# Moving the layer-1 context bias from the PE product into the GpSimd residual path, with a few jobs rescheduled

A Trainium2 kernel in raw Bass, reviewed for correctness before it was run.

## The reference

~~~python
import numpy as np
import jax
import jax.numpy as jnp
def _softmax(x, axis=-1):
    return jax.nn.softmax(x, axis=axis)
def _gelu(x):
    return jax.nn.gelu(x, approximate=True)
def _silu(x):
    return jax.nn.silu(x)
def _sigmoid(x):
    return jax.nn.sigmoid(x)
def _layernorm(x, axis=-1, eps=1e-05):
    m = jnp.mean(x, axis=axis, keepdims=True)
    v = jnp.var(x, axis=axis, keepdims=True)
    return (x - m) / jnp.sqrt(v + eps)
def _scatter_add(tgt, idx, src, axis=0):
    return tgt.at[idx].add(src)
def _segment_sum(src, seg, n):
    return jax.ops.segment_sum(src, seg, n)
kernel_name = 'mk_adj_seq_d2_adj_r2_1f9991'
def setup_inputs(seed: int=0):
    np.random.seed(seed)
    _w = jnp.asarray
    def _rec_inputs():
        import jax
        import jax.numpy as jnp
        _gk = jax.random.key(seed)
        x = 7.22e-05 + 1 * jax.random.normal(jax.random.fold_in(_gk, 1), (16, 512, 256), jnp.float32)
        _a = jax.random.bernoulli(jax.random.fold_in(_gk, 2), 0.0078125, (16, 512, 512))
        _a = jnp.logical_or(_a, jnp.swapaxes(_a, -1, -2))
        _a = jnp.logical_or(_a, jnp.eye(512, dtype=bool))
        adj = _a.astype(jnp.int32)
        return (x, adj)
    x, adj = _rec_inputs()
    def _L0_gnn_setup():
        import jax, jax.numpy as jnp
        import numpy as np
        B, N, E, FF, L = (8, 1024, 256, 128, 2)
        LN_EPS = 1e-05
        SCALE = float(np.sqrt(FF))
        def layer_norm(x, g, b):
            m = jnp.mean(x, axis=-1, keepdims=True)
            v = jnp.mean(jnp.square(x - m), axis=-1, keepdims=True)
            return (x - m) * jax.lax.rsqrt(v + LN_EPS) * g + b
        key = jax.random.key(seed)
        ks = jax.random.split(key, 9)
        s = 0.02
        node_fts = jax.random.normal(ks[0], (B, N, E), jnp.float32)
        rel_edges = jax.random.randint(ks[1], (B, N, N), 0, 2, jnp.int32)
        Wq = jax.random.normal(ks[2], (L, FF, E), jnp.float32) * s
        bq = jnp.zeros((L, FF), jnp.float32)
        Wk = jax.random.normal(ks[3], (L, FF, E), jnp.float32) * s
        bk = jnp.zeros((L, FF), jnp.float32)
        Wc = jax.random.normal(ks[4], (L, E, E), jnp.float32) * s
        ln_g = jnp.ones((L, E), jnp.float32)
        ln_b = jnp.zeros((L, E), jnp.float32)
        return {'node_fts': node_fts, 'rel_edges': rel_edges, 'Wq': Wq, 'bq': bq, 'Wk': Wk, 'bk': bk, 'Wc': Wc, 'ln_g': ln_g, 'ln_b': ln_b}
    _L0_gnn_all = _L0_gnn_setup()
    _L0_gnn_in = {k: v for k, v in _L0_gnn_all.items() if k in ('Wq', 'bq', 'Wk', 'bk', 'Wc', 'ln_g', 'ln_b')}
    del _L0_gnn_all
    def _L1_gnn_setup():
        import jax, jax.numpy as jnp
        import numpy as np
        B, N, D, H = (4, 1024, 256, 8)
        HD = D // H
        EPS = 1e-05
        key = jax.random.key(seed)
        ks = jax.random.split(key, 12)
        x = jax.random.normal(ks[0], (B, N, D), dtype=jnp.float32)
        adj = jax.random.randint(ks[1], (B, N, N), 0, 2, dtype=jnp.int32)
        adj = jnp.maximum(adj, jnp.eye(N, dtype=jnp.int32)[None, :, :])
        s = 1.0 / np.sqrt(D)
        Wq = jax.random.uniform(ks[2], (D, D), jnp.float32, -s, s)
        bq = jnp.zeros((D,), jnp.float32)
        Wk = jax.random.uniform(ks[3], (D, D), jnp.float32, -s, s)
        bk = jnp.zeros((D,), jnp.float32)
        Wv = jax.random.uniform(ks[4], (D, D), jnp.float32, -s, s)
        bv = jnp.zeros((D,), jnp.float32)
        Wo = jax.random.uniform(ks[5], (D, D), jnp.float32, -s, s)
        bo = jnp.zeros((D,), jnp.float32)
        gamma = jnp.ones((D,), jnp.float32)
        beta = jnp.zeros((D,), jnp.float32)
        return {'x': x, 'adj': adj, 'Wq': Wq, 'bq': bq, 'Wk': Wk, 'bk': bk, 'Wv': Wv, 'bv': bv, 'Wo': Wo, 'bo': bo, 'gamma': gamma, 'beta': beta}
    _L1_gnn_all = _L1_gnn_setup()
    _L1_gnn_in = {k: v for k, v in _L1_gnn_all.items() if k in ('Wq', 'bq', 'Wk', 'bk', 'Wv', 'bv', 'Wo', 'bo', 'gamma', 'beta')}
    del _L1_gnn_all
    return {'x': x, 'adj': adj, 'L0_gnn_Wq': _L0_gnn_in['Wq'], 'L0_gnn_bq': _L0_gnn_in['bq'], 'L0_gnn_Wk': _L0_gnn_in['Wk'], 'L0_gnn_bk': _L0_gnn_in['bk'], 'L0_gnn_Wc': _L0_gnn_in['Wc'], 'L0_gnn_ln_g': _L0_gnn_in['ln_g'], 'L0_gnn_ln_b': _L0_gnn_in['ln_b'], 'L1_gnn_Wq': _L1_gnn_in['Wq'], 'L1_gnn_bq': _L1_gnn_in['bq'], 'L1_gnn_Wk': _L1_gnn_in['Wk'], 'L1_gnn_bk': _L1_gnn_in['bk'], 'L1_gnn_Wv': _L1_gnn_in['Wv'], 'L1_gnn_bv': _L1_gnn_in['bv'], 'L1_gnn_Wo': _L1_gnn_in['Wo'], 'L1_gnn_bo': _L1_gnn_in['bo'], 'L1_gnn_gamma': _L1_gnn_in['gamma'], 'L1_gnn_beta': _L1_gnn_in['beta']}
def reference(x, adj, L0_gnn_Wq, L0_gnn_bq, L0_gnn_Wk, L0_gnn_bk, L0_gnn_Wc, L0_gnn_ln_g, L0_gnn_ln_b, L1_gnn_Wq, L1_gnn_bq, L1_gnn_Wk, L1_gnn_bk, L1_gnn_Wv, L1_gnn_bv, L1_gnn_Wo, L1_gnn_bo, L1_gnn_gamma, L1_gnn_beta):
    import jax
    import jax.numpy as jnp
    def _L0_gnn_ref(node_fts, rel_edges, Wq, bq, Wk, bk, Wc, ln_g, ln_b):
        import jax, jax.numpy as jnp
        import numpy as np
        B, N, E, FF, L = (8, 1024, 256, 128, 2)
        LN_EPS = 1e-05
        SCALE = float(np.sqrt(FF))
        def layer_norm(x, g, b):
            m = jnp.mean(x, axis=-1, keepdims=True)
            v = jnp.mean(jnp.square(x - m), axis=-1, keepdims=True)
            return (x - m) * jax.lax.rsqrt(v + LN_EPS) * g + b
        x = node_fts
        mask = rel_edges == 0
        for k in range(L):
            q = jnp.einsum('bnd,fd->bnf', x, Wq[k]) + bq[k]
            kk = jnp.einsum('bnd,fd->bnf', x, Wk[k]) + bk[k]
            scores = jnp.einsum('bof,bif->boi', q, kk) / SCALE
            scores = jnp.where(mask, -10000000000.0, scores)
            attn = jax.nn.softmax(scores, axis=2)
            attn = jnp.where(mask, 0.0, attn)
            ctx = jnp.einsum('boi,bid->bod', attn, x)
            ctx = jnp.einsum('bnd,ed->bne', ctx, Wc[k])
            x = layer_norm(x + ctx, ln_g[k], ln_b[k])
        return x
    def _L1_gnn_ref(x, adj, Wq, bq, Wk, bk, Wv, bv, Wo, bo, gamma, beta):
        import jax, jax.numpy as jnp
        import numpy as np
        B, N, D, H = (4, 1024, 256, 8)
        HD = D // H
        EPS = 1e-05
        b, n, d = x.shape
        scale = 1.0 / np.sqrt(HD).astype(np.float32)
        q = (x @ Wq + bq).reshape(b, n, H, HD)
        k = (x @ Wk + bk).reshape(b, n, H, HD)
        v = (x @ Wv + bv).reshape(b, n, H, HD)
        scores = jnp.einsum('bnhd,bmhd->bhnm', q, k) * scale
        mask = (adj == 0)[:, None, :, :]
        scores = jnp.where(mask, jnp.float32(-jnp.inf), scores)
        attn = jax.nn.softmax(scores, axis=-1)
        h = jnp.einsum('bhnm,bmhd->bnhd', attn, v).reshape(b, n, d)
        h = h @ Wo + bo
        y = h + x
        mu = jnp.mean(y, axis=-1, keepdims=True)
        var = jnp.mean(jnp.square(y - mu), axis=-1, keepdims=True)
        return (y - mu) * jax.lax.rsqrt(var + EPS) * gamma + beta
    x = _L0_gnn_ref(x, adj, L0_gnn_Wq, L0_gnn_bq, L0_gnn_Wk, L0_gnn_bk, L0_gnn_Wc, L0_gnn_ln_g, L0_gnn_ln_b)
    x = _L1_gnn_ref(x, adj, L1_gnn_Wq, L1_gnn_bq, L1_gnn_Wk, L1_gnn_bk, L1_gnn_Wv, L1_gnn_bv, L1_gnn_Wo, L1_gnn_bo, L1_gnn_gamma, L1_gnn_beta)
    return x
_drawn_inputs = setup_inputs
def setup_inputs(seed=0):
    import zlib
    import numpy as np
    out = dict(_drawn_inputs(seed))
    spreads = {'L0_gnn_bq': (0.0, 0.8),
     'L0_gnn_bk': (0.0, 0.8),
     'L0_gnn_ln_g': (1.0, 0.2),
     'L0_gnn_ln_b': (0.0, 0.1),
     'L1_gnn_bq': (0.0, 0.8),
     'L1_gnn_bk': (0.0, 0.8),
     'L1_gnn_bv': (0.0, 0.1),
     'L1_gnn_bo': (0.0, 0.1),
     'L1_gnn_gamma': (1.0, 0.2),
     'L1_gnn_beta': (0.0, 0.1)}
    factors = {'L0_gnn_Wq': 3.66, 'L0_gnn_Wk': 3.491}
    for name, (base, spread) in spreads.items():
        noise = np.random.default_rng([zlib.crc32(name.encode()), seed]).standard_normal(out[name].shape)
        drawn = base * np.exp(spread * noise) if base else spread * noise
        out[name] = jnp.asarray(drawn.astype(out[name].dtype))
    for name, factor in factors.items():
        out[name] = (out[name] * factor).astype(out[name].dtype)
    return out
~~~

## The kernel before

This version passed the check below.

Parts that the change does not touch are left out, as marked.

~~~python
from contextlib import ExitStack
import concourse.bass as bass
from concourse import mybir
P = 128
NB, N, D = 16, 512, 256
F = 128
H, HD = 8, 32
NT = N // P
DC = D // P
LN_EPS = 1e-5
L0_SCALE = float(F) ** -0.5 / 256
L1_SCALE = float(HD) ** -0.5 / 256
MASKED = -1e33
UP = 16.0
NONE_LEFT = 1e28
SUM_FLOOR = 0.5
LOOP_SLOTS = [("H", 3, "i"), ("H", 4, "i"), ("H", 5, "i"), ("L", 0, "i+2"), ("H", 6, "i"), ("H", 7, "i"),
              ("H", 0, "i+1"), ("H", 1, "i+1"), ("H", 2, "i+1"), ("L", 1, "i+2")]
LOOPS = NB - 2
LOOP_TILES = len(LOOP_SLOTS) * NT
TAIL_SLOTS = [("H", h, "i") for h in range(3, 8)] + [("H", h, "i+1") for h in range(8)]
AHEAD = 4
PT_RING = 5
MASKS = 3
SBANKS = 3
LOOP_JOBS = [
# ... lines 27 to 31 left out
    ("XW", (2, 0), "i+2", 0, (8, 10)),
    ("QH", (1, 2), "i+1", 0, (12, 13)),
    ("AV", (0, 1), "i+2", 0, (14, 15, 16, 17)),
    ("V", (0, 2), "i+1", 0, (18, 37)),
    ("QH", (2, 0), "i+1", 1, (19, 21)),
    ("N", None, "i+2", 0, (18,)),
    ("R", None, "i", 1, (22,)),
    ("OG", (1, 2), "i", 1, (22, 24, 26)),
    ("QK", (0, 2), "i+2", 1, (27, 28)),
    ("M", None, "i+3", 0, (29,)),
    ("M", None, "i+3", 1, (32,)),
    ("XW", (1, 0), "i+2", 1, (30, 35)),
    ("WO", (0, 2), "i", 0, (32, 34)),
    ("AV", (1, 2), "i+2", 1, (38, 39, None, None)),
]
PRO_BLOCKS = [
    (3, [("L", 0, 0), ("L", 0, 1)],
     [("X", (0, 1), 0, 0), ("S", None, 0, 0), ("QK", (2, 0), 0, 0), ("XW", (1, 2), 0, 0)],
     [("D", None, 0, 0, (1,)),
      ("QK", (0, 1), 1, 0, (0, 0)),
# ... lines 52 to 82 left out
TAIL_JOBS = [
# ... lines 84 to 99 left out
PRO_TILES = NT * sum(len(slots) for _, slots, _, _ in PRO_BLOCKS)
PROMPT = {("QK", 1, 0, 0), ("QK", 1, 0, 1), ("W", 0, 1, 0), ("AV", 0, 0, 2), ("AV", 0, 0, 3), ("X", 0, 1, 0),
          ("X", 0, 1, 1), ("QK", 0, 1, 0), ("QK", 0, 1, 1), ("AV", 1, 0, 2), ("AV", 1, 0, 3), ("B", 0, 0, 0),
          ("W", 0, 1, 1), ("XW", 0, 1, 0)}
PARTS = {"AV": 4, "OG": 3, "R": 1, "N": 1, "S": 1, "B": 1, "Z": 1, "U": 1, "C": 1, "D": 1, "M": 1}
PRO_SLOTS = sum(len(slots) for _, slots, _, _ in PRO_BLOCKS)
LOOP_COPIES = [(), (3,), (3,), (), (3,), (), (1, 3), (3,), (), ()]
PRO_COPIES, TAIL_COPIES = [(3,)] * (PRO_SLOTS - 3) + [(1, 3)] * 3, [(3,)] * 5 + [(1, 3)] * 8
DVE_COPIES = PRO_COPIES + LOOP_COPIES * LOOPS + TAIL_COPIES
def graph_attention(nc, x, adj, l0, l1, out):
    fp32, fp16, bf16, i32 = mybir.dt.float32, mybir.dt.float16, mybir.dt.bfloat16, mybir.dt.int32
    ALU, ACT = mybir.AluOpType, mybir.ActivationFunctionType
    ALONG = mybir.AxisListType.X
# ... lines 113 to 116 left out
    with ctx:
        def sb(name, shape, dt=fp32):
            return ctx.enter_context(nc.sbuf_tensor(name, shape, dt))
        def sem(name):
            return ctx.enter_context(nc.semaphore(name))
        wq0 = sb("wq0", [P, 2, 2, DC, F], fp16)
        wk0 = sb("wk0", [P, 2, 2, DC, F], fp16)
        wc0 = sb("wc0", [P, 2, 2, DC, D], fp16)
        wq1 = sb("wq1", [P, 2, DC, D], fp16)
        wk1 = sb("wk1", [P, 2, DC, D], fp16)
        wv1 = sb("wv1", [P, 2, DC, D], fp16)
        wo1 = sb("wo1", [P, DC, D])
        wo_h = sb("wo_h", [P, 2, DC, D], fp16)
        bq0 = sb("bq0", [P, 2])
        bk0 = sb("bk0", [P, 2])
        bq1 = sb("bq1", [P, DC])
        bk1 = sb("bk1", [P, DC])
        gain_up = sb("gain_up", [P, 2, DC])
        gain_c = sb("gain_c", [P, 2, DC])
        shift_c = sb("shift_c", [P, 2, DC])
        bx1 = sb("bx1", [P, D], fp16)
        mean_64 = sb("mean_64", [P, P], fp16)
        bv1 = sb("bv1", [P, D])
        bv_wide = sb("bv_wide", [P, DC, P])
        gain = sb("gain", [P, 3, D])
        shift = sb("shift", [P, 3, D])
        ident = sb("ident", [P, P])
        minus_half = sb("minus_half", [P, NT])
        x0 = sb("x0", [P, NT, D])
        x1 = sb("x1", [P, NT, D])
        x2 = sb("x2", [P, NT, D])
        adj_t = sb("adj_t", [P, NT, N], i32)
        masks = [sb(f"mask{n}", [P, NT, N], bf16) for n in range(MASKS)]
        xs = sb("xs", [P, 2, DC, NT, P], fp16)
        ys = sb("ys", [P, 2, DC, NT, P], fp16)
        xt = sb("xt", [P, 2, 2, DC, N], fp16)
        qt0 = sb("qt0", [P, 2, N], fp16)
        kt0 = sb("kt0", [P, 2, N], fp16)
        xw = sb("xw", [P, 2, NT, D], fp16)
        pt_l = sb("pt_l", [P, 2, NT, N], fp16)
        y_l = sb("y_l", [P, NT, D])
        xt2 = sb("xt2", [P, 2, DC, N], fp16)
        parts = sb("parts", [P, DC, 4, N], fp16)
        stack = sb("stack", [P, H, 2, N], fp16)
        v1 = sb("v1", [P, 2, NT, D])
        pt_h = sb("pt_h", [P, PT_RING, NT, N])
        rb = sb("rb", [P, N])
        ot = sb("ot", [P, 2, N])
        ot_h = sb("ot_h", [P, 2, 2, N], fp16)
        y_f = sb("y_f", [P, NT, D])
        masked_s = sb("masked_s", [P, 4, N])
        probs = sb("probs", [P, 4, N])
        nm_l = sb("nm_l", [P, 2, NT])
        nm_h = sb("nm_h", [P, H, NT])
        sum_l = sb("sum_l", [P, 2, NT, 2])
        sum_h = sb("sum_h", [P, H, NT])
        some_l = sb("some_l", [P, NT])
        r_l = sb("r_l", [P, NT])
        r_h = sb("r_h", [P, 4, NT])
        r_wide = ot[:, 1].rearrange("p (t h d) -> p t h d", t=NT, h=4)
        stats = {s: sb(f"stats_{s}", [P, NT, 6]) for s in "LF"}
        moments = {s: sb(f"moments_{s}", [P, NT, 3]) for s in "LF"}
        minus_mean = {s: sb(f"minus_mean_{s}", [P, NT]) for s in "LF"}
        var_eps = {s: sb(f"var_eps_{s}", [P, NT]) for s in "LF"}
        rstd = {s: sb(f"rstd_{s}", [P, NT]) for s in "LF"}
        shift_wide = rb[:].rearrange("p (l c n) -> p l c n", l=2, c=DC)
        bo1 = ot[:, 1, 0:D]
# ... lines 184 to 187 left out
        raw, at = {}, 3 * NT * N
        for name, width in (("wq0", 2 * DC * F), ("wk0", 2 * DC * F), ("wc0", 2 * DC * D),
                            ("wq1", DC * D), ("wk1", DC * D), ("wv1", DC * D)):
            raw[name] = raw_flat[:, at:at + width]
            at += width
        ps_s = [ctx.enter_context(nc.psum_tensor(f"ps_s{n}", [P, N], fp32)) for n in range(SBANKS)]
        ps_t = [ctx.enter_context(nc.psum_tensor(f"ps_t{n}", [P, NT, P], fp32)) for n in range(2)]
        ps_j = [ctx.enter_context(nc.psum_tensor(f"ps_j{n}", [P, N], fp32)) for n in range(3)]
        bounce = nc.dram_tensor("bounce", [DC, 4, HD, 4, N], fp16).ap()
        weights_in = sem("weights_in")
        ident_zero, ident_in, half_in = sem("ident_zero"), sem("ident_in"), sem("half_in")
        mean_in, bo_added, bx1_hi = sem("mean_in"), sem("bo_added"), sem("bx1_hi")
        pt_lo_ready, xw_hi = sem("pt_lo_ready"), sem("xw_hi")
        x_in, x1_in, adj1_in = sem("x_in"), sem("x1_in"), sem("adj1_in")
        adj_in = [sem(f"adj_in{h}") for h in range(2)]
        mask_ready = sem("mask_ready")
        scores_done, masked, exps = sem("scores_done"), sem("masked"), sem("exps")
        transposed, copied_act, copied_dve = sem("transposed"), sem("copied_act"), sem("copied_dve")
        done = {j: sem(f"{j}_done") for j in
                ("QK", "AV", "XW", "Q", "K", "V", "O", "RB", "WO")}
        xs_hi, xs_ready, ys_hi, ys_ready = sem("xs_hi"), sem("xs_ready"), sem("ys_hi"), sem("ys_ready")
# ... lines 209 to 212 left out
        biases0_in, biases_in, bias0_ready = sem("biases0_in"), sem("biases_in"), sem("bias0_ready")
        bias_sums, bias_ready = sem("bias_sums"), sem("bias_ready")
        bias_added = sem("bias_added")
        head_sums, head_added, head_bias_ready = sem("head_sums"), sem("head_added"), sem("head_bias_ready")
# ... lines 217 to 241 left out
        FIRST = 2
# ... lines 243 to 245 left out
        N_BIASES_IN = 3
        N_WEIGHTS_IN = 2 + 2 * 3
# ... lines 248 to 253 left out
        def l_buffer(b, l):
            return 1 if isinstance(b, int) and (b, l) == (1, 0) else l
        def sums_buffer(b, l):
            return b if early(b, 2) else l
        def y_of(b, l):
# ... lines 259 to 300 left out
        def in_pairs(b):
            return b < NB - 1
        def early(count, n):
            return isinstance(count, int) and count < n
        def settle(eng):
            eng.sem_inc(waits_passed, 1)
        def program(walk):
# ... lines 308 to 330 left out
        class block:
            def __init__(self, q0, slots, pre=(), jobs=(), last=(), before=False, after=None, at=0, ahead=AHEAD, prev=None):
                self.q0, self.slots, self.before, self.after, self.at = q0, slots, before, after, at
                self.n, self.ahead, self.prev = len(slots) * NT, ahead, prev
# ... lines 335 to 379 left out
        PART_PAIRS = ((0, 0), (0, 1), (1, 0))
# ... lines 381 to 392 left out
        def _(sp):
            def load_adj(b, h):
                if not early(b, 2):
                    sp.wait_ge(mask_ready, 2 * (0 if early(b, 3) else b - 1) + h + 1)
                    settle(sp)
                sp.dma_start(adj_tile(b, h), adj_v[b][:, 2 * h:2 * h + 2]).then_inc(adj_loaded(b, h)[0], 16)
# ... lines 399 to 405 left out
            def load_x(b):
                if not early(b, 2):
                    sp.wait_ge(y_ready["L"], 2 * nth(0 if early(b, 3) else b - 1, 0) + 2)
                    settle(sp)
                sp.dma_start(x_tile(b)[:], x_v[b]).then_inc(x_loaded(b)[0], 16)
            def turn_x(b, l):
                L = nth(b, l)
# ... lines 413 to 459 left out
            for dst, src in ((bq0, l0["bq"]), (bk0, l0["bk"])):
                sp.dma_start(dst[:], src).then_inc(biases0_in, 16)
            load_x(1)
            load_adj(0, 0)
            load_adj(0, 1)
            for dst, src in ((gain_c[:].rearrange("p l c -> p (l c)"), l0["g_c"]),
                             (shift_c[:].rearrange("p l c -> p (l c)"), l0["b_c"])):
                sp.dma_start(dst, src).then_inc(weights1_in, 16)
            load_layer(1, weights1_in)
            for name, src in (("wq1", l1["Wq"]), ("wk1", l1["Wk"]), ("wv1", l1["Wv"])):
                load_raw(name, src, weights1_in)
            turn_x(1, 0)
            for dst, src in ((bq1, l1["bq"]), (bk1, l1["bk"])):
                sp.dma_start(dst[:], src).then_inc(biases_in, 16)
            sp.dma_start(bv1[:], l1["bv"].partition_broadcast(P)).then_inc(biases_in, 16)
            load_adj(1, 0)
# ... lines 476 to 504 left out
            stack_parts(1, i + 1, (q0 + 6) * NT)
            q0 = slots_before(LOOPS)
            turn_x2(LOOPS + 1)
            stack_parts(0, LOOPS + 1, (q0 + 1) * NT)
            stack_parts(1, LOOPS + 1, (q0 + 5) * NT)
            for t in range(NT):
                sp.wait_ge(last_rows, t + 1)
                sp.dma_start(out_v[NB - 1][:, t], y_f[:, t]).then_inc(last_stored, 16)
            sp.wait_ge(last_stored, 16 * NT)
        @blk.gpsimd
        def _(pool):
            pool.memset(ident[:], 1.0).then_inc(ident_zero, 1)
            pool.memset(minus_half[:], -0.5).then_inc(half_in, 1)
            pool.memset(sum_l[:, :, :, 1:2], SUM_FLOOR).then_inc(floors_in, 1)
            for s in "LF":
                pool.memset(moments[s][:, :, 2:3], LN_EPS).then_inc(floors_in, 1)
            pool.memset(mean_64[:], 1.0 / 64).then_inc(mean_in, 1)
            pool.wait_ge(ident_zero, 1)
            pool.affine_select(out=ident[:], in_=ident[:], compare_op=ALU.is_equal, fill=0.0, base=0,
                               pattern=[[-1, P]], channel_multiplier=1).then_inc(ident_in, 1)
            def rstd_of(s, c):
                pool.wait_ge(moments_ready[s], c + 1)
                pool.tensor_tensor(rstd[s][:], var_eps[s][:], minus_half[:], ALU.pow).then_inc(rstd_ready[s], 1)
            def gain_and_shift(s, c, y, norm, dst):
                g = gain[:, norm:norm + 1, :].to_broadcast([P, NT, D])
                h = shift[:, norm:norm + 1, :].to_broadcast([P, NT, D])
                pool.tensor_tensor(dst[:], y[:], g, ALU.mult).then_inc(gained[s], 1)
                pool.wait_ge(gained[s], c + 1)
                if norm == 1 and early(c, 3):
                    pool.wait_ge(shift_ready, 1)
                pool.tensor_tensor(dst[:], dst[:], h, ALU.add).then_inc(ln_done[s], 1)
            def split(src, dst, high, ready, n):
                src = src[:].rearrange("p t (c k) -> p c t k", c=DC)
                pool.tensor_copy(dst[:, 0], src).then_inc(high, 1)
                if ready is not None:
                    pool.wait_ge(high, n + 1)
                    pool.tensor_tensor(dst[:, 1], src, dst[:, 0], ALU.subtract).then_inc(ready, 1)
            def split_x(b):
                pool.wait_ge(*x_loaded(b))
                settle(pool)
                if not early(b, 2):
                    pool.wait_ge(xt_in, 16 * dma_turn(b - 1, 0))
                    settle(pool)
                split(x_tile(b), xs, xs_hi, xs_ready, b - 1)
            def split_y(b, l):
                rstd_of("L", nth(b, l))
                pool.wait_ge(normed["L"], nth(b, l) + 1)
                settle(pool)
                if b == 0:
                    return
                if b > 1:
                    pool.wait_ge(xt2_in, 16 * (b - 1))
                    settle(pool)
                if l == 1:
                    pool.wait_ge(xt_in, 16 * dma_turn(b, 1))
                    settle(pool)
                split(y_of(b, l), ys, ys_hi, ys_ready, dma_turn(b, l) - 1)
            def layer_norm_l0(b, l, dst):
                split_y(b, l)
                gain_and_shift("L", nth(b, l), y_l, l, dst)
            def low_weights(n, m):
                full, part, width = split_weights[n][m]
                up = y_f[:].rearrange("p t d -> p (t d)")[:, m % 2 * DC * D:m % 2 * DC * D + DC * width]
                pool.wait_ge(scaled, 1)
                pool.wait_ge(weights_hi, 3 + (3 * (n - 1) + m + 1) * DC)
                settle(pool)
                for c in range(DC):
                    at = slice(c * width, (c + 1) * width)
                    last = pool.tensor_scalar(up[:, at], full[:, at], gain_up[:, n - 1, c:c + 1], None, ALU.mult)
                last.then_inc(weights_up, 1)
                pool.wait_ge(weights_up, 1 if n == 1 else m + 2)
                pool.tensor_tensor(part(1), up, part(0), ALU.subtract).then_inc(low_weights_ready, 1)
            def split_wo():
                pool.tensor_scalar(wo1[:], wo1[:], UP, None, ALU.mult).then_inc(wo_up, 1)
                pool.wait_ge(wo_up, 1)
                pool.tensor_copy(wo_h[:, 0], wo1[:]).then_inc(wo_hi, 1)
                pool.wait_ge(wo_hi, 1)
                pool.tensor_tensor(wo_h[:, 1], wo1[:], wo_h[:, 0], ALU.subtract).then_inc(wo_ready, 1)
            def split_o(b, g):
                pool.wait_ge(ot_ready, FIRST + 2 * b + g + 1)
                settle(pool)
# ... lines 586 to 589 left out
                pool.wait_ge(ot_hi, 2 * b + g + 1)
                pool.tensor_tensor(ot_h[:, 1, g], ot[:, g], ot_h[:, 0, g], ALU.subtract).then_inc(ot_lo, 1)
            def residual(b):
                pool.wait_ge(ln_done["L"], 2 * NB if isinstance(b, int) and b == NB - 1 else 2 * b + 3)
                settle(pool)
                pool.tensor_copy(y_f[:], x2[:]).then_inc(xres_ready, 1)
            def finish(b):
                rstd_of("F", b)
                pool.wait_ge(rstd_ready["F"], b + 1)
                settle(pool)
                for t in range(NT):
                    last = pool.tensor_scalar(y_f[:, t], y_f[:, t], minus_mean["F"][:, t:t + 1],
                                              rstd["F"][:, t:t + 1], ALU.add, ALU.mult)
                last.then_inc(normed["F"], 1)
                pool.wait_ge(normed["F"], b + 1)
                gain_and_shift("F", b, y_f, 2, y_f)
                pool.wait_ge(ln_done["F"], b + 1)
                pool.dma_start(out_v[b], y_f[:]).then_inc(out_stored, 16)
                pool.wait_ge(out_stored, 16 * (b + 1))
            split_x(1)
            pool.wait_ge(weights_in, 16 * N_WEIGHTS_IN)
            split_wo()
            pool.tensor_tensor(shift[:, 1], shift[:, 1], bo1, ALU.add).then_inc(bo_added, 1)
            pool.wait_ge(bo_added, 1)
            split_y(0, 0)
            pool.wait_ge(weights_ready, 1)
            low_weights(1, 2)
            gain_and_shift("L", nth(0, 0), y_l, 0, x1)
            low_weights(2, 0)
            low_weights(2, 1)
            split_y(1, 0)
            low_weights(2, 2)
            pool.wait_ge(low_weights_ready, 4)
            pool.tensor_tensor(y_f[:], y_turn, gain[:, 0:1, :].to_broadcast([P, NT, D]), ALU.mult)\
                .then_inc(gained["L"], 1)
            split_y(0, 1)
            pool.wait_ge(y_ready["L"], 2 * nth(0, 1) + 2)
            settle(pool)
            pool.wait_ge(gained["L"], nth(1, 0) + 1)
            pool.tensor_tensor(x1[:], y_f[:], shift[:, 0:1, :].to_broadcast([P, NT, D]), ALU.add)\
                .then_inc(ln_done["L"], 1)
            pool.tensor_tensor(x2[:], y_l[:], gain[:, 1:2, :].to_broadcast([P, NT, D]), ALU.mult)\
                .then_inc(gained["L"], 1)
            split_x(2)
            pool.wait_ge(gained["L"], nth(0, 1) + 1)
            pool.wait_ge(shift_ready, 1)
            pool.tensor_tensor(x2[:], x2[:], shift[:, 1:2, :].to_broadcast([P, NT, D]), ALU.add)\
                .then_inc(ln_done["L"], 1)
            for i in range(LOOPS - 1):
                residual(i)
                layer_norm_l0(i + 1, 1, x2)
                split_o(i, 0)
                layer_norm_l0(i + 2, 0, x1)
                split_x(i + 3)
                split_o(i, 1)
                finish(i)
            residual(LOOPS - 1)
            layer_norm_l0(LOOPS, 1, x2)
            split_o(LOOPS - 1, 0)
            layer_norm_l0(LOOPS + 1, 0, x1)
            split_o(LOOPS - 1, 1)
            finish(LOOPS - 1)
            residual(NB - 2)
            layer_norm_l0(NB - 1, 1, x2)
            split_o(NB - 2, 0)
            split_o(NB - 2, 1)
            finish(NB - 2)
            residual(NB - 1)
            rstd_of("F", NB - 1)
        @blk.tensor
        def _(pe):
            def bank(index, occupants):
                for name, b, l, half in occupants:
                    if name == "B":
                        pe.wait_ge(bias_ready, 1)
                    if name == "Z":
                        pe.wait_ge(head_bias_ready, 1)
# ... lines 667 to 687 left out
            def scores(q, r, kind, n, b, pos):
# ... lines 689 to 701 left out
                else:
                    if r == 0 and n % 4 == 0:
                        pe.wait_ge(stacked[n // 4], 16 * 8 * (b + 1))
                    pe.matmul(dst, stack[:, n, 0, r * P:(r + 1) * P], stack[:, n, 1, :],
                              start=True, stop=True).then_inc(scores_done, 1)
            def split_product(dst, lhs, rhs, chunks=DC, more=False):
                terms = [(a, c, e) for e in range(chunks) for a, c in PART_PAIRS]
                for n, (a, c, e) in enumerate(terms):
# ... lines 710 to 722 left out
            def job(name, banks, b, l, half, before, blk_):
                L = nth(b, l)
# ... lines 725 to 784 left out
                if name == "AV":
                    r = half
                    pe.wait_ge(pt_lo_ready, NT * L + r + 1)
                    if r == 0:
                        pe.wait_ge(xw_ready, 2 * L + 2)
                    out_bank = bank(banks[r // 2], before if r % 2 == 0 else ())
                    at = (r % 2) * D
                    last = split_product(out_bank[:, at:at + D], lambda a, t: pt_l[:, a, t, r * P:(r + 1) * P],
                                         lambda a, t: xw[:, a, t], NT)
                    last.then_inc(done["AV"], 1)
                if name == "XW":
                    wait_xt(pe, b, l)
                    out_bank = bank(banks[half], before)
                    if early(L, 1):
                        pe.wait_ge(weights0_ready, 3)
                    if early(b, 1) and l == 1:
                        pe.wait_ge(bias_ready, 1)
                        pe.wait_ge(low_weights_ready, 1)
                    for t in range(2):
                        at = (2 * half + t) * P
                        last = split_product(out_bank[:, t * D:(t + 1) * D], lambda a, c: xt[:, l_buffer(b, l), a, c, at:at + P],
                                             lambda a, c: wc0[:, a, l, c], more=l == 1)
                        if l == 1:
                            last = pe.matmul(out_bank[:, t * D:(t + 1) * D], mean_64[:], bx1[:],
                                             start=False, stop=True)
                    last.then_inc(done["XW"], 1)
                if name == "QH":
                    wait_xt2(pe, b)
                    if early(b, 1) and half == 0:
                        pe.wait_ge(weights_in, 16 * N_WEIGHTS_IN)
                        pe.wait_ge(low_weights_ready, 4)
                    out_bank = bank(banks[half], before)
                    w = (wq1, wk1)[half]
                    last = split_product(out_bank[:], lambda a, c: w[:, a, c, l * P:(l + 1) * P],
                                         lambda a, c: xt2[:, a, c])
                    last.then_inc(done["QK"[half]], 1)
                if name == "V":
                    wait_xt2(pe, b)
                    out_bank = bank(banks[half], before)
                    for t in range(2):
                        at = (2 * half + t) * P
# ... lines 826 to 868 left out
            def walk(b_):
                for j in b_.pre:
                    job(*j, b_)
                for k in range(b_.n):
# ... lines 873 to 875 left out
                            scores(*t)
                        ahead = []
                    transposes(*b_.tile(k), b_.tile(k - 2))
                    for t in ahead:
                        scores(*t)
                    for j in b_.jobs.get(k, ()):
                        job(*j, b_)
            pe.sem_inc(done["RB"], FIRST)
            pe.wait_ge(ident_in, 1)
            pe.wait_ge(mean_in, 1)
            program(walk)
        @blk.scalar
        def _(act):
            def exp(q, r, kind, n, b, pos):
                tile = NT * q + r
                act.wait_ge(masked, tile + 1)
                if not early(tile, 4):
                    act.wait_ge(transposed, tile - 3)
                nm, total = (nm_l, sum_l[:, :, :, 0]) if kind == "L" else (nm_h, sum_h)
                n = sums_buffer(b, n) if kind == "L" else n
                act.activation(probs[:, r], masked_s[:, r], ACT.Exp, bias=nm[:, n, r:r + 1], scale=-1.0,
                               accum_out=total[:, n, r:r + 1]).then_inc(exps, 1)
            def copy_tile(q, r, kind, n, b, pos):
                act.wait_ge(transposed, NT * q + r + 1)
                dst = (pt_l[:, 0] if kind == "L" else pt_of(b, n))[:, :, r * P:(r + 1) * P]
                act.activation(dst, ps_t[r % 2][:], ACT.Copy).then_inc(copied_act, 1)
            def job(name, banks, b, l, half, before, blk_):
                L = nth(b, l)
                if name == "S":
                    act.wait_ge(weights0_in, 16 * N_WEIGHTS0_IN)
                    for full, part, _ in split_weights[0]:
                        act.activation(part(0), full, ACT.Copy, scale=UP).then_inc(weights_hi, 1)
                    act.wait_ge(bias0_ready, 1)
                if name == "W" and half == 0:
# ... lines 910 to 927 left out
                if name == "QK":
                    act.wait_ge(done["QK"], 2 * L + half + 1)
                    dst, bias = q_and_k(b, l)[half], (bq0, bk0)[half]
                    if early(b, 1) and l == 1:
                        act.wait_ge(bias_ready, 1)
                    act.activation(dst[:, 0], bank, ACT.Identity, bias=bias[:, l:l + 1]).then_inc(qk_hi, 1)
                if name == "XW":
                    act.wait_ge(done["XW"], 2 * L + half + 1)
# ... lines 936 to 938 left out
                if name == "V":
                    act.wait_ge(done["V"], 2 * b + half + 1)
                    act.activation(v1[:, b % 2, 2 * half:2 * half + 2].rearrange("p t d -> p (t d)"), bank, ACT.Copy,
                                   scale=1 / UP).then_inc(v_ready, 1)
                if name == "QH":
                    act.wait_ge(done["QK"[half]], DC * b + l + 1)
# ... lines 945 to 965 left out
            def copy_now(b_, k):
                t = b_.tile(k)
# ... lines 968 to 972 left out
        def _(dve):
# ... lines 974 to 989 left out
            def copy_tile(q, r, kind, n, b, pos):
                dve.wait_ge(transposed, NT * q + r + 1)
                dst = (pt_l[:, 0] if kind == "L" else pt_of(b, n))[:, :, r * P:(r + 1) * P]
                dve.tensor_copy(dst, ps_t[r % 2][:]).then_inc(copied_dve, 1)
            def low_tile(q, r, kind, n, b, pos):
                dve.wait_ge(transposed, NT * q + r + 1)
# ... lines 996 to 998 left out
            def statistics(s, c, y, half):
# ... lines 1000 to 1003 left out
                if half == 1:
# ... lines 1005 to 1011 left out
                    dve.tensor_reduce(var_eps[s][:], moments[s][:, :, 1:3], ALONG, ALU.add)\
                        .then_inc(moments_ready[s], 1)
            def low_part(dst, full, high, ready):
                dve.tensor_tensor(dst, full, high, ALU.subtract).then_inc(ready, 1)
            def low_weights(n, which=range(3)):
                for m, (full, part, width) in enumerate(split_weights[n]):
# ... lines 1018 to 1031 left out
            def make_mask(b, h):
                dve.wait_ge(*adj_loaded(b, h))
                settle(dve)
                dve.tensor_scalar(masks[b % MASKS][:, 2 * h:2 * h + 2], adj_tile(b, h), 0.0, MASKED, ALU.is_equal,
                                  ALU.mult).then_inc(mask_ready, 1)
            def job(name, banks, b, l, half, before, blk_):
                L = nth(b, l)
                if name == "S":
                    low_weights(0)
                    dve.wait_ge(biases0_in, 16 * N_BIASES0_IN)
                    dve.tensor_scalar(bq0[:, 0:1], bq0[:, 0:1], UP, None, ALU.mult)
                    dve.tensor_scalar(bk0[:, 0:1], bk0[:, 0:1], UP, None, ALU.mult).then_inc(bias0_ready, 1)
                    make_mask(0, 0)
                    make_mask(0, 1)
                if name == "D":
                    dve.wait_ge(weights1_in, 16 * N_WEIGHTS1_IN)
                    dve.tensor_scalar(gain_up[:], gain_c[:], UP, None, ALU.mult).then_inc(scaled, 1)
                    dve.tensor_copy(shift_wide, shift_c[:].unsqueeze(3).to_broadcast([P, 2, DC, P]))\
                        .then_inc(wide_ready, 1)
                if name == "B":
                    dve.wait_ge(bias_sums, 1)
                    wide = ps_j[banks[0]][:]
                    sums = wide[:, D:]
                    dve.tensor_tensor(bq0[:, 1:2], bq0[:, 1:2], sums[:, 0:1], ALU.add)
                    dve.tensor_tensor(bk0[:, 1:2], bk0[:, 1:2], sums[:, 1:2], ALU.add).then_inc(bias_added, 1)
                    dve.wait_ge(bias_added, 1)
                    for bias in (bq0[:, 1:2], bk0[:, 1:2]):
                        dve.tensor_scalar(bias, bias, UP, None, ALU.mult)
                    dve.tensor_scalar(bx1[:], wide[:, 0:D], UP, None, ALU.mult).then_inc(bx1_hi, 1)
                    dve.wait_ge(bx1_hi, 1)
                    lower = slice(P // 2, P)
                    dve.scalar_tensor_tensor(bx1[lower], wide[lower, 0:D], UP, bx1[lower], ALU.mult, ALU.subtract)\
                        .then_inc(bias_ready, 1)
                if name == "Z":
                    dve.wait_ge(biases_in, 16 * N_BIASES_IN)
                    dve.wait_ge(head_sums, 1)
                    sums = ps_j[banks[0]]
                    dve.tensor_tensor(bq1[:], bq1[:], sums[:, 0:2], ALU.add)
                    dve.tensor_tensor(bk1[:], bk1[:], sums[:, 2:4], ALU.add).then_inc(head_added, 1)
                    dve.wait_ge(head_added, 1)
                    dve.tensor_scalar(bq1[:], bq1[:], UP, None, ALU.mult)
                    dve.tensor_scalar(bk1[:], bk1[:], UP, None, ALU.mult).then_inc(head_bias_ready, 1)
                if name == "U":
                    dve.wait_ge(bv_sums, 1)
                    dve.tensor_copy(bv_wide[:], ps_j[banks[0]][:, 0:2].unsqueeze(2).to_broadcast([P, DC, P])).then_inc(bv_ready, 1)
                if name == "C":
                    dve.wait_ge(bv_through, 1)
                    dve.wait_ge(bo_added, 1)
                    dve.scalar_tensor_tensor(shift[:, 1], ps_j[banks[0]][:, 0:D], 1 / UP, shift[:, 1], ALU.mult,
                                             ALU.add).then_inc(shift_ready, 1)
                if name == "W" and half:
                    dve.wait_ge(scaled, 1)
# ... lines 1084 to 1096 left out
                if name == "R":
                    g = l
                    G = 2 * b + g
# ... lines 1100 to 1110 left out
                if name == "QK":
                    dve.wait_ge(qk_hi, 2 * L + half + 1)
                    dst, bias = q_and_k(b, l)[half], (bq0, bk0)[half]
                    dve.scalar_tensor_tensor(dst[:, 1], bank, bias[:, l:l + 1], dst[:, 0],
                                             ALU.add, ALU.subtract).then_inc(qk_ready, 1)
                if name == "XW":
                    dve.wait_ge(xw_hi, 2 * L + half + 1)
                    dve.scalar_tensor_tensor(xw[:, 1, nts], two, 1 / UP, xw[:, 0, nts], ALU.mult,
                                             ALU.subtract).then_inc(xw_ready, 1)
                if name == "AV" and half % 2 == 1:
                    if half == 1:
                        dve.wait_ge(done["AV"], NT * L + 2)
                        dve.wait_ge(exps, NT * (blk_.slot_of("L", l, b) + 1))
                        if early(L, 1):
                            dve.wait_ge(floors_in, 3)
                        dve.tensor_reduce(some_l[:], sum_l[:, sums_buffer(b, l)], ALONG, ALU.max).then_inc(some_ready, 1)
                        dve.wait_ge(some_ready, L + 1)
                        dve.reciprocal(r_l[:], some_l[:]).then_inc(r_l_ready, 1)
                        dve.wait_ge(r_l_ready, L + 1)
                        if (b, l) == (1, 0):
                            dve.wait_ge(bo_added, 1)
                        elif not early(L, 1):
                            dve.wait_ge(gained["L"], 1 if (b, l) == (0, 1) else L)
                        if l == 0:
                            dve.wait_ge(*x_loaded(b))
                        else:
                            dve.wait_ge(ln_done["L"], nth(b, 0) + 1)
                    dve.wait_ge(done["AV"], NT * L + half + 1)
                    src = x1 if l else x_tile(b)
                    for t in range(2):
                        nt = half - 1 + t
# ... lines 1142 to 1152 left out
                if name == "OG" and half == 2:
                    g = l
                    dve.wait_ge(done["O"], 2 * (2 * b + g + 1))
                    dve.wait_ge(rb_ready, FIRST + 2 * b + g + 1)
                    dve.tensor_tensor(ot[:, g], ps_j[banks[0]][:], rb[:], ALU.mult).then_inc(ot_ready, 1)
                if name == "WO":
                    dve.wait_ge(done["WO"], 2 * b + half + 1)
                    dve.wait_ge(xres_ready, b + 1)
                    dve.scalar_tensor_tensor(y_f[:, nts], two, 1 / UP, y_f[:, nts], ALU.mult,
                                             ALU.add).then_inc(y_ready["F"], 1)
                    statistics("F", b, y_f, half)
            def walk(b_):
                for j in b_.pre:
                    job(*j, b_)
                for k in range(b_.n):
                    for t in b_.tiles_at(k, b_.ahead - 1):
                        mask(*t)
                    t = b_.tile(k)
# ... lines 1171 to 1181 left out
            for t in range(NT):
                dve.scalar_tensor_tensor(y_f[:, t], y_f[:, t], minus_mean["F"][:, t:t + 1], gain[:, 2],
                                         ALU.add, ALU.mult).then_inc(normed["F"], 1)
            dve.wait_ge(rstd_ready["F"], NB)
            for t in range(NT):
                dve.wait_ge(normed["F"], NB - 1 + t + 1)
                dve.scalar_tensor_tensor(y_f[:, t], y_f[:, t], rstd["F"][:, t:t + 1], shift[:, 2],
                                         ALU.mult, ALU.add).then_inc(last_rows, 1)
def kernel(**inputs):
    import numpy as _np
# ... lines 1192 to 1196 left out
    def dram(name, a):
        a = _np.ascontiguousarray(a)
        arrays[name] = a
        return nc.dram_tensor(name, a.shape, _mybir.dt.from_np(a.dtype), kind="ExternalInput").ap()
# ... lines 1201 to 1227 left out
    out = nc.dram_tensor("out_dram", arrays["x_dram"].shape, _mybir.dt.float32, kind="ExternalOutput").ap()
# ... lines 1229 to 1232 left out
~~~

## The change

The constant row that the folded layer-0 shift contributes to layer 1's context was added by an extra `mean_64` matmul in every layer-1 XW tile. This version drops those matmuls. GpSimd adds `bx1` to the residual `x1` instead, multiplied per row by `has_l`, which is min(softmax sum, 1) and so is 0 for a row without neighbours. `ln_done["L"]` now fires after that add. The mask jobs, `split_x` and `split_o` are reordered to balance the engines.

~~~diff
--- before.py
+++ after.py
@@ -37,10 +37,10 @@
     ("N", None, "i+2", 0, (18,)),
     ("R", None, "i", 1, (22,)),
     ("OG", (1, 2), "i", 1, (22, 24, 26)),
     ("QK", (0, 2), "i+2", 1, (27, 28)),
-    ("M", None, "i+3", 0, (29,)),
-    ("M", None, "i+3", 1, (32,)),
+    ("M", None, "i+3", 0, (33,)),
+    ("M", None, "i+3", 1, (34,)),
     ("XW", (1, 0), "i+2", 1, (30, 35)),
     ("WO", (0, 2), "i", 0, (32, 34)),
     ("AV", (1, 2), "i+2", 1, (38, 39, None, None)),
 ]
@@ -133,10 +133,9 @@
         bk1 = sb("bk1", [P, DC])
         gain_up = sb("gain_up", [P, 2, DC])
         gain_c = sb("gain_c", [P, 2, DC])
         shift_c = sb("shift_c", [P, 2, DC])
-        bx1 = sb("bx1", [P, D], fp16)
-        mean_64 = sb("mean_64", [P, P], fp16)
+        bx1 = sb("bx1", [P, D])
         bv1 = sb("bv1", [P, D])
         bv_wide = sb("bv_wide", [P, DC, P])
         gain = sb("gain", [P, 3, D])
         shift = sb("shift", [P, 3, D])
@@ -167,11 +166,13 @@
         masked_s = sb("masked_s", [P, 4, N])
         probs = sb("probs", [P, 4, N])
         nm_l = sb("nm_l", [P, 2, NT])
         nm_h = sb("nm_h", [P, H, NT])
-        sum_l = sb("sum_l", [P, 2, NT, 2])
+        sum_l = sb("sum_l", [P, 2, NT, 3])
         sum_h = sb("sum_h", [P, H, NT])
         some_l = sb("some_l", [P, NT])
+        has_l = sb("has_l", [P, 2, NT])
+        zero = sb("zero", [P, 1])
         r_l = sb("r_l", [P, NT])
         r_h = sb("r_h", [P, 4, NT])
         r_wide = ot[:, 1].rearrange("p (t h d) -> p t h d", t=NT, h=4)
         stats = {s: sb(f"stats_{s}", [P, NT, 6]) for s in "LF"}
@@ -195,9 +196,9 @@
         ps_j = [ctx.enter_context(nc.psum_tensor(f"ps_j{n}", [P, N], fp32)) for n in range(3)]
         bounce = nc.dram_tensor("bounce", [DC, 4, HD, 4, N], fp16).ap()
         weights_in = sem("weights_in")
         ident_zero, ident_in, half_in = sem("ident_zero"), sem("ident_in"), sem("half_in")
-        mean_in, bo_added, bx1_hi = sem("mean_in"), sem("bo_added"), sem("bx1_hi")
+        bo_added, shifted, bx_spread = sem("bo_added"), sem("shifted"), sem("bx_spread")
         pt_lo_ready, xw_hi = sem("pt_lo_ready"), sem("xw_hi")
         x_in, x1_in, adj1_in = sem("x_in"), sem("x1_in"), sem("adj1_in")
         adj_in = [sem(f"adj_in{h}") for h in range(2)]
         mask_ready = sem("mask_ready")
@@ -515,11 +516,12 @@
         def _(pool):
             pool.memset(ident[:], 1.0).then_inc(ident_zero, 1)
             pool.memset(minus_half[:], -0.5).then_inc(half_in, 1)
             pool.memset(sum_l[:, :, :, 1:2], SUM_FLOOR).then_inc(floors_in, 1)
+            pool.memset(zero[:], 0.0).then_inc(floors_in, 1)
+            pool.memset(sum_l[:, :, :, 2:3], 1.0).then_inc(floors_in, 1)
             for s in "LF":
                 pool.memset(moments[s][:, :, 2:3], LN_EPS).then_inc(floors_in, 1)
-            pool.memset(mean_64[:], 1.0 / 64).then_inc(mean_in, 1)
             pool.wait_ge(ident_zero, 1)
             pool.affine_select(out=ident[:], in_=ident[:], compare_op=ALU.is_equal, fill=0.0, base=0,
                                pattern=[[-1, P]], channel_multiplier=1).then_inc(ident_in, 1)
             def rstd_of(s, c):
@@ -531,9 +533,9 @@
                 pool.tensor_tensor(dst[:], y[:], g, ALU.mult).then_inc(gained[s], 1)
                 pool.wait_ge(gained[s], c + 1)
                 if norm == 1 and early(c, 3):
                     pool.wait_ge(shift_ready, 1)
-                pool.tensor_tensor(dst[:], dst[:], h, ALU.add).then_inc(ln_done[s], 1)
+                pool.tensor_tensor(dst[:], dst[:], h, ALU.add).then_inc(shifted if norm == 0 else ln_done[s], 1)
             def split(src, dst, high, ready, n):
                 src = src[:].rearrange("p t (c k) -> p c t k", c=DC)
                 pool.tensor_copy(dst[:, 0], src).then_inc(high, 1)
                 if ready is not None:
@@ -558,8 +560,20 @@
                 if l == 1:
                     pool.wait_ge(xt_in, 16 * dma_turn(b, 1))
                     settle(pool)
                 split(y_of(b, l), ys, ys_hi, ys_ready, dma_turn(b, l) - 1)
+            def add_bx(b, dst):
+                if early(b, 1):
+                    pool.wait_ge(bias_ready, 1)
+                    settle(pool)
+                spread = (y_f if early(b, 2) else y_l)[:]
+                for t in range(NT):
+                    last = pool.tensor_scalar(spread[:, t], bx1[:], zero[:], has_l[:, b % 2, t:t + 1], ALU.add, ALU.mult)
+                last.then_inc(bx_spread, 1)
+                pool.wait_ge(bx_spread, b + 1)
+                pool.wait_ge(shifted, b + 1)
+                last = pool.tensor_tensor(dst[:], dst[:], spread, ALU.add)
+                last.then_inc(ln_done["L"], 1)
             def layer_norm_l0(b, l, dst):
                 split_y(b, l)
                 gain_and_shift("L", nth(b, l), y_l, l, dst)
             def low_weights(n, m):
@@ -614,8 +628,9 @@
             split_y(0, 0)
             pool.wait_ge(weights_ready, 1)
             low_weights(1, 2)
             gain_and_shift("L", nth(0, 0), y_l, 0, x1)
+            add_bx(0, x1)
             low_weights(2, 0)
             low_weights(2, 1)
             split_y(1, 0)
             low_weights(2, 2)
@@ -626,9 +641,10 @@
             pool.wait_ge(y_ready["L"], 2 * nth(0, 1) + 2)
             settle(pool)
             pool.wait_ge(gained["L"], nth(1, 0) + 1)
             pool.tensor_tensor(x1[:], y_f[:], shift[:, 0:1, :].to_broadcast([P, NT, D]), ALU.add)\
-                .then_inc(ln_done["L"], 1)
+                .then_inc(shifted, 1)
+            add_bx(1, x1)
             pool.tensor_tensor(x2[:], y_l[:], gain[:, 1:2, :].to_broadcast([P, NT, D]), ALU.mult)\
                 .then_inc(gained["L"], 1)
             split_x(2)
             pool.wait_ge(gained["L"], nth(0, 1) + 1)
@@ -639,16 +655,18 @@
                 residual(i)
                 layer_norm_l0(i + 1, 1, x2)
                 split_o(i, 0)
                 layer_norm_l0(i + 2, 0, x1)
+                split_o(i, 1)
                 split_x(i + 3)
-                split_o(i, 1)
+                add_bx(i + 2, x1)
                 finish(i)
             residual(LOOPS - 1)
             layer_norm_l0(LOOPS, 1, x2)
             split_o(LOOPS - 1, 0)
             layer_norm_l0(LOOPS + 1, 0, x1)
             split_o(LOOPS - 1, 1)
+            add_bx(LOOPS + 1, x1)
             finish(LOOPS - 1)
             residual(NB - 2)
             layer_norm_l0(NB - 1, 1, x2)
             split_o(NB - 2, 0)
@@ -797,17 +815,13 @@
                     out_bank = bank(banks[half], before)
                     if early(L, 1):
                         pe.wait_ge(weights0_ready, 3)
                     if early(b, 1) and l == 1:
-                        pe.wait_ge(bias_ready, 1)
                         pe.wait_ge(low_weights_ready, 1)
                     for t in range(2):
                         at = (2 * half + t) * P
                         last = split_product(out_bank[:, t * D:(t + 1) * D], lambda a, c: xt[:, l_buffer(b, l), a, c, at:at + P],
-                                             lambda a, c: wc0[:, a, l, c], more=l == 1)
-                        if l == 1:
-                            last = pe.matmul(out_bank[:, t * D:(t + 1) * D], mean_64[:], bx1[:],
-                                             start=False, stop=True)
+                                             lambda a, c: wc0[:, a, l, c])
                     last.then_inc(done["XW"], 1)
                 if name == "QH":
                     wait_xt2(pe, b)
                     if early(b, 1) and half == 0:
@@ -881,9 +895,8 @@
                     for j in b_.jobs.get(k, ()):
                         job(*j, b_)
             pe.sem_inc(done["RB"], FIRST)
             pe.wait_ge(ident_in, 1)
-            pe.wait_ge(mean_in, 1)
             program(walk)
         @blk.scalar
         def _(act):
             def exp(q, r, kind, n, b, pos):
@@ -1056,13 +1069,9 @@
                     dve.tensor_tensor(bk0[:, 1:2], bk0[:, 1:2], sums[:, 1:2], ALU.add).then_inc(bias_added, 1)
                     dve.wait_ge(bias_added, 1)
                     for bias in (bq0[:, 1:2], bk0[:, 1:2]):
                         dve.tensor_scalar(bias, bias, UP, None, ALU.mult)
-                    dve.tensor_scalar(bx1[:], wide[:, 0:D], UP, None, ALU.mult).then_inc(bx1_hi, 1)
-                    dve.wait_ge(bx1_hi, 1)
-                    lower = slice(P // 2, P)
-                    dve.scalar_tensor_tensor(bx1[lower], wide[lower, 0:D], UP, bx1[lower], ALU.mult, ALU.subtract)\
-                        .then_inc(bias_ready, 1)
+                    dve.tensor_copy(bx1[:], wide[:, 0:D]).then_inc(bias_ready, 1)
                 if name == "Z":
                     dve.wait_ge(biases_in, 16 * N_BIASES_IN)
                     dve.wait_ge(head_sums, 1)
                     sums = ps_j[banks[0]]
@@ -1121,10 +1130,12 @@
                     if half == 1:
                         dve.wait_ge(done["AV"], NT * L + 2)
                         dve.wait_ge(exps, NT * (blk_.slot_of("L", l, b) + 1))
                         if early(L, 1):
-                            dve.wait_ge(floors_in, 3)
-                        dve.tensor_reduce(some_l[:], sum_l[:, sums_buffer(b, l)], ALONG, ALU.max).then_inc(some_ready, 1)
+                            dve.wait_ge(floors_in, 5)
+                        if l == 0:
+                            dve.tensor_reduce(has_l[:, b % 2], sum_l[:, sums_buffer(b, l), :, 0:3:2], ALONG, ALU.min)
+                        dve.tensor_reduce(some_l[:], sum_l[:, sums_buffer(b, l), :, 0:2], ALONG, ALU.max).then_inc(some_ready, 1)
                         dve.wait_ge(some_ready, L + 1)
                         dve.reciprocal(r_l[:], some_l[:]).then_inc(r_l_ready, 1)
                         dve.wait_ge(r_l_ready, L + 1)
                         if (b, l) == (1, 0):
~~~

## The check

The check is the build for the chip, then a run in the instruction-level simulator with its race detector on. The run must end, and the outputs must be finite and agree with the reference within bounds. The ways it can end:

A. it passes
B. a data race: two accesses to the same memory (SBUF, PSUM or DRAM) that nothing orders, a PSUM bank conflict among them
C. a semaphore race: a wait that different increments can meet, or an increment or clear that is not ordered with a wait and can change what the wait sees
D. deadlock or hang: instructions wait on each other for ever, whether the build finds the cycle, the simulator stops, or the run times out
E. NaN or inf turns up in an output or on the way
F. wrong values: finite, but they differ from the reference by more than the check allows
G. a read of memory that was never written or still holds another tile's data, or an access out of bounds
H. the build refuses the kernel: no space, an operand or instruction that the hardware rules do not allow, or a check of the builder such as low-precision accumulation
I. the chip stops the program with an error

## The review, before the run

**Algebra.** The context is (P·xw)/sum plus `bx1` times sum/sum, so adding `bx1·has` to the residual is equivalent. The old route scaled by `UP` and divided it out later. The new `bx1` is a plain fp32 copy of `wide[:, 0:D]`, so the scales agree. A row with a neighbour has exp(0)=1 in its sum, so min(sum, 1) is 1; an empty row gives 0. Both layers use the same mask, so taking `has_l` from l=0 is valid.

**`ln_done["L"]` counts.** The Pool order is (0,0)→1, (1,0)→2, (0,1)→3. Trip i then adds (i+1,1)→4+2i and (i+2,0)→5+2i. Only the norm-0 increment moved, to the end of `add_bx`, and no other `ln_done` increment falls between its old and new places. `residual(b)` waits for 2b+3, and 32 at the end; both are reached. `shifted` and `bx_spread` each gain one per batch and are awaited at `b + 1`.

**`floors_in`.** Five memsets increment it and the wait is now 5. `zero` is therefore finished before DVE signals the first moments, which Pool awaits before `add_bx(0)`.

**`has_l`.** DVE writes slot b%2 in AV(b,0), before `moments_ready`, and Pool waits for that in `rstd_of`. The rewrite in AV(b+2,0) follows AV(b,1) on DVE, which waited for `ln_done["L"], nth(b, 0) + 1`, now after `add_bx(b)`. Safe.

**`y_l` as scratch, b≥2.** Pool's reads of `y_l` are closed by the `gained` wait before `add_bx`. The next DVE write is AV(b,1). Its `gained` wait alone would no longer suffice, but the same block also waits on `ln_done`. Batches 0 and 1 use `y_f`, which keeps (0,1)'s live `y_l` intact during `add_bx(1)`.

**`x1`.** Its reader AV(b,1) waits for the delayed `ln_done`. The next writer still follows `moments_ready` or `y_ready`.

**`y_f` as scratch, b<2: least trust.** `add_bx(0)` reads `y_f`, then `low_weights(2, 0)` overwrites half of it, waiting only on `scaled` and `weights_hi`. For b=1, `x1 = y_f + shift` is followed at once by tensor_scalars writing `y_f`; the wait on `shifted` comes later. Both are write-after-read on Pool alone. The old code guarded such a case with `pool.wait_ge(low_weights_ready, 4)`. The Trainium skill's GPSIMD Engine Reference says each core serves its own 16 partitions and starts the next instruction after finishing its share. These are elementwise accesses to the same partitions, so the read precedes the overwrite. A detector that demands a semaphore even here would report it. Every read-after-write pair has its wait (`bx_spread`, `shifted`).

**Deadlock.** Pool now stops at `bias_ready` before `split_y(1, 0)`. Job B must precede QK(0,1)'s bias add, while normalising (1,0) needs AV(1,0), which comes later; the hidden prologue leaves a small doubt. In the loop, AV(i+2,1) at k=38 needs `split_o(i, 1)` (OG at 22–26) and `split_x(i + 3)` (load gated by AV(i+2,0)). Neither depends on AV(i+2,1). The M jobs keep the order h=0, h=1, and their masks are next needed in the following trip.

**PE.** `more` falls back to False, so each product closes its own group. The wait on `low_weights_ready` still covers `wc0`. Bank reuse after B still waits for `bias_ready`, now carried by the last read of `wide`.

**Operands and space.** Both pointer scalars are fp32 `[P,1]`, the form `finish` already uses. `0:3:2` selects the total and the constant 1. SBUF grows by roughly 350 bytes per partition; the visible buffers total about 207,000 bytes, under the roughly 208 KiB that the Trainium skill's SBUF page gives. The semaphore count is unchanged.

Chances: A 61%, B 24%, C 2%, D 6%, E 1%, F 2%, G 1%, H 2%, I 1%.

Forecast: A

## The result

The version failed with a data race.

~~~text
RaceCondition: Single-core race (core 0)
WRITE(y_f) without proper synchronization with prior op READ(y_f) which is Pool instruction #30, but this WRITE is only synchronized with Pool instructions through #29.
Prior Instruction I-1341 :  PL TensorTensor wait:S[shifted]>=1 out=[dt.float32@x1_set:[[1024, 128], [1, 1024]]] in=[dt.float32@x1_set:[[1024, 128], [1, 1024]], dt.float32@y_f_set:[[1024, 128], [1, 1024]]] op=AluOpType.add  update:S[ln_done_L]++1
Current Instruction I-1345 :  PL TensorScalarPtr out=[dt.float32@y_f_set:[[1024, 128], [1, 256]]] in=[dt.float32@pt_h_set+8192:[[10240, 128], [1, 256]], dt.float32@gain_up_set+2:[[4, 128], [1, 1]]] op0=AluOpType.mult reverse0=False op1=AluOpType.bypass reverse1=False apply_transpose=False is_tensor_scalar_addr=False is_scalar_tensor_tensor=False is_tensor_tensor_scan=False negate_second_output=False 
~~~

## The repair

A later version passed the same check. Against the failing version:

~~~diff
--- before.py
+++ after.py
@@ -559,24 +559,24 @@
                     settle(pool)
                 if l == 1:
                     pool.wait_ge(xt_in, 16 * dma_turn(b, 1))
                     settle(pool)
                 split(y_of(b, l), ys, ys_hi, ys_ready, dma_turn(b, l) - 1)
             def add_bx(b, dst):
                 if early(b, 1):
                     pool.wait_ge(bias_ready, 1)
                     settle(pool)
+                pool.wait_ge(shifted, b + 1)
                 spread = (y_f if early(b, 2) else y_l)[:]
                 for t in range(NT):
                     last = pool.tensor_scalar(spread[:, t], bx1[:], zero[:], has_l[:, b % 2, t:t + 1], ALU.add, ALU.mult)
                 last.then_inc(bx_spread, 1)
                 pool.wait_ge(bx_spread, b + 1)
-                pool.wait_ge(shifted, b + 1)
                 last = pool.tensor_tensor(dst[:], dst[:], spread, ALU.add)
                 last.then_inc(ln_done["L"], 1)
             def layer_norm_l0(b, l, dst):
                 split_y(b, l)
                 gain_and_shift("L", nth(b, l), y_l, l, dst)
             def low_weights(n, m):
                 full, part, width = split_weights[n][m]
                 up = y_f[:].rearrange("p t d -> p (t d)")[:, m % 2 * DC * D:m % 2 * DC * D + DC * width]
                 pool.wait_ge(scaled, 1)
@@ -624,18 +624,19 @@
             pool.wait_ge(weights_in, 16 * N_WEIGHTS_IN)
             split_wo()
             pool.tensor_tensor(shift[:, 1], shift[:, 1], bo1, ALU.add).then_inc(bo_added, 1)
             pool.wait_ge(bo_added, 1)
             split_y(0, 0)
             pool.wait_ge(weights_ready, 1)
             low_weights(1, 2)
             gain_and_shift("L", nth(0, 0), y_l, 0, x1)
             add_bx(0, x1)
+            pool.wait_ge(ln_done["L"], 1)
             low_weights(2, 0)
             low_weights(2, 1)
             split_y(1, 0)
             low_weights(2, 2)
             pool.wait_ge(low_weights_ready, 4)
             pool.tensor_tensor(y_f[:], y_turn, gain[:, 0:1, :].to_broadcast([P, NT, D]), ALU.mult)\
                 .then_inc(gained["L"], 1)
             split_y(0, 1)
             pool.wait_ge(y_ready["L"], 2 * nth(0, 1) + 2)
~~~

## Which parts matter

Each of these was run through the same check:

- only the part of the repair at lines 568 to 568 (from `spread = (y_f if early(b, 2) else y_l)[:]`) of the failing version: failed with a data race, as before
- only the part of the repair at lines 573 to 573 (from `pool.wait_ge(shifted, b + 1)`) of the failing version: failed with a data race, as before
- only the part of the repair at lines 633 to 633 (from `low_weights(2, 0)`) of the failing version: failed with a data race, as before
- the repair without its part at lines 568 to 568 (from `spread = (y_f if early(b, 2) else y_l)[:]`) of the failing version: failed with a data race, as before
- the repair without its part at lines 573 to 573 (from `pool.wait_ge(shifted, b + 1)`) of the failing version: passed the check
- the repair without its part at lines 633 to 633 (from `low_weights(2, 0)`) of the failing version: failed with a data race, as before

## Why

The fault is two write-after-read pairs on `y_f`, both inside the GpSimd program, with no wait that orders the read before the later write. The tool reported the first.

**First pair.** `add_bx(0, x1)` uses `y_f` as scratch, because `spread = (y_f if early(b, 2) else y_l)[:]` selects it for batches 0 and 1.

- Four `tensor_scalar` instructions fill it. The last one increments `bx_spread`, and Pool waits for that.
- `last = pool.tensor_tensor(dst[:], dst[:], spread, ALU.add)` then reads all 1024 elements per partition and increments `ln_done["L"]`. This is I-1341 in the message.
- The next Pool work is `low_weights(2, 0)`. For m=0 its `up` is the first 512 elements of `y_f`.
- It waits on `scaled` and `weights_hi`, which other engines increment. Neither tells Pool that its own add has finished.
- The first `pool.tensor_scalar(up[:, at], ...)` then writes 256 elements.

I-1345 fits this instruction. `gain_up_set+2` is layer index 1, chunk 0. In `raw`, the start 3·4·512 = 6144 plus 512 + 512 + 1024 gives 8192, the offset of `wq1`.

The latest Pool completion awaited is that of the last scratch fill. That agrees with the message's "only synchronized with Pool instructions through #29", the reading add being #30.

**Second pair.** For batch 1, `x1 = y_f + shift` reads `y_f` and increments `shifted`. `add_bx(1, x1)` then at once writes `y_f` with its four `tensor_scalar`s. Its `pool.wait_ge(shifted, b + 1)` stands after those writes, in time for the final add but too late for them.

**The repair.**

- `pool.wait_ge(ln_done["L"], 1)` before `low_weights(2, 0)` orders the first pair: the count becomes 1 exactly when the reading add of `add_bx(0)` completes.
- `pool.wait_ge(shifted, b + 1)` at the top of `add_bx` orders the second pair and still covers the final add's read of `dst`.
- Deleting the old `shifted` wait is tidying. The repair with the old wait left in also passed.

The runs of parts support this. With only the `ln_done` wait added, the old `shifted` wait is still present and the kernel still races, which fits the second pair. With only the early `shifted` wait added, it still races, which fits the first. So both waits are needed.

The run of the repair without the early `shifted` wait says less. It has no `shifted` wait at all, so it changes two things at once. Whether the `bx_spread` wait, which names Pool instructions later than the shift add, still orders the read of `dst` is not shown.

For b of 2 and more the scratch is `y_l`. Its last Pool read, the gain multiply, is closed by the `gained` wait, so no further line was needed there. After `add_bx(1)`, the next visible Pool write of `y_f` is in `residual(0)`, behind `ln_done["L"]` reaching 3.

Both waits name the completion of the conflicting read, so they establish the missing order and do not merely hide the report. The moved M jobs, the `split_x` and `split_o` order, `has_l`, `floors_in` and the removed matmuls have no part in the fault. The repair leaves them unchanged, and the repaired version passed.

The messages of the part runs are not printed, so which pair each one reported is inferred from the code.

## On a chip

Harm on a chip looks unlikely, but this was not run. The Trainium skill's GPSIMD Engine Reference says each core serves its own 16 partitions and begins the next instruction as soon as it has finished its share of the previous one, and both accesses in each pair are elementwise on the same partitions. That this makes the read safe is an inference from the page, whose measured stale reads concern partitions written by a different core.

## The review in hindsight

The review found both pairs, called them the place of least trust, and stated that `low_weights(2, 0)` waits "only on `scaled` and `weights_hi`". It named the cause and still chose A, leaving B at 24%.

The step that went wrong is resting the forecast on "These are elementwise accesses to the same partitions, so the read precedes the overwrite." That is an argument about the chip. The check is a simulator whose race detector looks for an ordering by semaphore, and the review assumed without support that it would credit the order inside a Pool core.

The code pointed the other way, in a line the review itself quoted. Before `pool.tensor_tensor(y_f[:], y_turn, ...)` the earlier, passing version waits with `pool.wait_ge(low_weights_ready, 4)`. As far as the printed code shows, that wait serves only to finish the elementwise Pool read of `y_f` in `low_weights(2, 2)` before Pool overwrites `y_f`. It is the same kind of pair, guarded, and the two new pairs had no such wait. The sentence "A detector that demands a semaphore even here would report it" should have decided the forecast.

The other clearances, on `ln_done["L"]` counts, `has_l`, `floors_in`, space and deadlock, agree with the repaired version passing.

## What to carry to other kernels

When a change borrows an existing buffer as scratch, list the last read and the last write before the first new write and the next write after the last new read, same-engine ones included, and find a semaphore wait or an explicit drain for each. Program order on one engine did not satisfy the race detector for write-after-read on GpSimd, even with elementwise accesses to the same partitions. Check where a wait stands as well as whether it exists: a wait placed after the scratch writes protects a later read but not those writes. Judge by the rule the checker applies, and treat an argument that the chip would be safe as a separate question.
